# A change to a kernel

A Trainium2 kernel in Tile for eight cores. Each change is traced through the code before it is run; then its result is given, and at the end why.

## The inputs

From the reference program:

~~~python
kernel_name = 'mk_pixart_seq_d1_seqx_r2_87c654'
~~~

The reference program's inputs, by name, type and shape, before any split over the cores:

~~~text
x: bfloat16 [16, 224, 512]
cond_1024: bfloat16 [16, 512]
ctx_1024: bfloat16 [16, 750, 512]
L0_xcond_W_mod: bfloat16 [512, 3072]
L0_xcond_b_mod: bfloat16 [3072]
L0_xcond_W_qkv: bfloat16 [512, 1536]
L0_xcond_b_qkv: bfloat16 [1536]
L0_xcond_W_proj: bfloat16 [512, 512]
L0_xcond_b_proj: bfloat16 [512]
L0_xcond_W_qc: bfloat16 [512, 512]
L0_xcond_b_qc: bfloat16 [512]
L0_xcond_W_kvc: bfloat16 [512, 1024]
L0_xcond_b_kvc: bfloat16 [1024]
L0_xcond_W_cproj: bfloat16 [512, 512]
L0_xcond_b_cproj: bfloat16 [512]
L0_xcond_W_mlp1: bfloat16 [512, 2048]
L0_xcond_b_mlp1: bfloat16 [2048]
L0_xcond_W_mlp2: bfloat16 [2048, 512]
L0_xcond_b_mlp2: bfloat16 [512]
~~~

## The kernel

This version passes the check below.

~~~python
import concourse.bass as bass
import concourse.tile as tile
from concourse import mybir
from concourse.masks import make_identity
from concourse.replica_groups import get_cc_xor_peer_info
BF = mybir.dt.bfloat16
F32 = mybir.dt.float32
AF = mybir.ActivationFunctionType
OP = mybir.AluOpType
PRE = "L0_xcond_"
R8 = ("core_a", "core_b", "hbm")
GROUPS = [list(range(8))]
N = 224
S = 750
KT = 125
HD = 32
SC = HD ** -0.5
def input_shard_spec():
    return {
        "x": (R8, None, None),
        "ctx_1024": (R8, None, None),
        PRE + "W_mod": (None, R8),
        PRE + "b_mod": (R8,),
    }
def kernel(tc, ins, outs):
    nc = tc.nc
    out = outs[0]
    w = {k[len(PRE):]: v for k, v in ins.items() if k.startswith(PRE)}
    x_in, c_in, ctx_in = ins["x"], ins["cond_1024"], ins["ctx_1024"]
    V, A, G, T = nc.vector, nc.scalar, nc.gpsimd, nc.tensor
    ET = mybir.EngineType
    with tc.tile_pool(name="per", bufs=1) as P, \
            tc.tile_pool(name="ov", bufs=1) as OV, \
            tc.tile_pool(name="wk", bufs=2) as K, \
            tc.tile_pool(name="pt", bufs=1) as PTP, \
            tc.psum_pool(name="psS", bufs=2) as psS, \
            tc.psum_pool(name="psO", bufs=1) as psO, \
            tc.psum_pool(name="psD", bufs=3) as psD:
        gated = []
        def load(dst, src, gate=True):
            i = nc.sync.dma_start(out=dst, in_=src)
            if gate:
                gated.append(i)
        c16 = OV.tile([16, 512], BF, name="c16", offset=49152)
        load(c16[:], c_in[:, :], False)
        Wmod = OV.tile([128, 4, 384], BF, name="Wmod", offset=49152 + 1024)
        load(Wmod[:], w["W_mod"][:, :].rearrange("(kc p) n -> p kc n", p=128), False)
        rows = P.tile([32, 128], BF, name="rows")
        rmod = P.tile([3, 128], BF, name="rmod")
        r128 = lambda ap: ap.rearrange("(r p) -> r p", p=128)
        A.dma_start(out=rmod[:], in_=r128(w["b_mod"][:]))
        A.dma_start(out=rows[0:4, :], in_=r128(w["b_qkv"][0:512]))
        A.dma_start(out=rows[4:8, :], in_=r128(w["b_qkv"][1024:1536]))
        A.dma_start(out=rows[8:12, :], in_=r128(w["b_qc"][:]))
        A.dma_start(out=rows[12:16, :], in_=r128(w["b_kvc"][512:1024]))
        A.dma_start(out=rows[16:32, :], in_=r128(w["b_mlp1"][:]))
        ctx_sb = [[OV.tile([KT, 3, 512], BF, name=f"ctx{b}{h}", offset=6144 * b + 3072 * h) for h in range(2)] for b in range(2)]
        def load_ctx(b, h, gate):
            load(ctx_sb[b][h][:], ctx_in[b, :, :].rearrange("(p t) d -> p t d", t=6)[:, 3 * h:3 * h + 3, :], gate)
        x_sb = [P.tile([128, 2, 512], BF, name=f"x_sb{b}") for b in range(2)]
        def load_x(b, gate):
            load(x_sb[b][:, 0, :], x_in[b, 0:128, :], gate)
            load(x_sb[b][:, 1, :], x_in[b, 96:224, :], gate)
        def wload(name, c0, c1, offset=None, gate=True):
            kin = w[name].shape[0] // 128
            if offset is None:
                t = P.tile([128, kin, c1 - c0], BF, name=f"w_{name}{c0}")
            else:
                t = OV.tile([128, kin, c1 - c0], BF, name=f"w_{name}{c0}", offset=offset)
            load(t[:], w[name][:, c0:c1].rearrange("(kc p) n -> p kc n", p=128), gate)
            return t
        load_x(0, False)
        load_ctx(0, 0, False)
        Wkc = wload("W_kvc", 0, 512, 24576, False)
        load_ctx(0, 1, False)
        Wqk = OV.tile([128, 4, 1024], BF, name="Wqk", offset=32768)
        for c0 in (0, 512):
            load(Wqk[:, :, c0:c0 + 512], w["W_qkv"][:, c0:c0 + 512].rearrange("(kc p) n -> p kc n", p=128))
        Wv = wload("W_qkv", 1024, 1536, 32768 + 8192)
        Wvc = wload("W_kvc", 512, 1024, 24576 + 4096)
        load_x(1, True)
        Wproj = wload("W_proj", 0, 512)
        brow = P.tile([128, 3, 512], BF, name="brow")
        for i, n in enumerate(("b_proj", "b_cproj", "b_mlp2")):
            load(brow[:, i, :], w[n][:].partition_broadcast(128))
        Wqc = wload("W_qc", 0, 512)
        load_ctx(1, 0, True)
        load_ctx(1, 1, True)
        Wcproj = wload("W_cproj", 0, 512)
        Wm1 = wload("W_mlp1", 0, 2048)
        Wm2 = wload("W_mlp2", 0, 512)
        ident = P.tile([128, 128], BF, name="ident")
        make_identity(nc, ident[:])
        mhalf = P.tile([128, 4], F32, name="mhalf")
        V.memset(mhalf[:], -0.5)
        ones = P.tile([128, 1], BF, name="ones")
        V.memset(ones[:], 1.0)
        flag = P.tile([1, 1], mybir.dt.int32, name="flag")
        rdall = P.tile([128, 16, 8], F32, name="rdall")
        tasks, avail = [], {}
        def add(name, cost, needs, fn, lat=0, **eng):
            tasks.append((name, cost, needs, fn, lat, eng))
        zeros = []
        def zero(name, needs, fn, lat=0, **eng):
            zeros.append((name, 0, needs, fn, lat, eng))
        clk = {"pe": 0, "act": 0, "dve": 0, "pool": 0, "open": 0}
        def run_tasks():
            todo = zeros + tasks
            zeros.clear()
            tasks.clear()
            while todo:
                best = None
                for i, (name, cost, needs, fn, lat, eng) in enumerate(todo):
                    if any(n not in avail for n in needs) or lat < 0 and name[-1] == "_" and clk["open"] > 1:
                        continue
                    t = max([avail[n] for n in needs], default=0)
                    if best is None or t < best[0]:
                        best = (t, i)
                    if t <= clk["pe"] + (250 if name[0] == "A" else 0):
                        best = (t, i)
                        break
                assert best is not None, [x[0] for x in todo][:5]
                name, cost, needs, fn, lat, eng = todo.pop(best[1])
                clk["pe"] = max(clk["pe"], best[0]) + cost
                fn()
                if name[-1] == "_" and name[:3] != "pp1":
                    clk["open"] += 1
                if name + "_" in avail and name[:3] != "pp1":
                    clk["open"] -= 1
                if name == "m2000" or name == "m2010":
                    clk["open"] += 1
                if name == "m2007" or name == "m2017":
                    clk["open"] -= 1
                end = clk["pe"]
                for e in ("dve", "act", "pool"):
                    if eng.get(e):
                        clk[e] = max(clk[e], clk["pe"] + 150) + eng[e]
                        end = max(end, clk[e] + 150)
                if "chain" in eng:
                    e, c = eng["chain"]
                    clk[e] = max(clk[e], end) + c
                    end = clk[e] + 150
                avail.setdefault(name, end + lat)
        def rstd_nmr(mv, n, np_, part=0, made=None):
            if part == 2:
                V.scalar_tensor_tensor(out=made[1][:np_], in0=mv[:np_, :, 0], scalar=-1.0, in1=made[0][:np_], op0=OP.mult, op1=OP.mult)
                return made
            ve = K.tile([128, n], F32, name="ve", tag=f"ve{n}", bufs=4)
            rs = K.tile([128, n], F32, name="rs", tag=f"rs{n}", bufs=6)
            nm = K.tile([128, n], F32, name="nm", tag=f"nm{n}", bufs=6)
            V.tensor_scalar(out=ve[:np_], in0=mv[:np_, :, 1], scalar1=1e-6, scalar2=None, op0=OP.add)
            G.tensor_tensor(out=rs[:np_], in0=ve[:np_], in1=mhalf[:np_, :n], op=OP.pow)
            if part == 1:
                return rs, nm
            V.scalar_tensor_tensor(out=nm[:np_], in0=mv[:np_, :, 0], scalar=-1.0, in1=rs[:np_], op0=OP.mult, op1=OP.mult)
            return rs, nm
        def stats(src, mv, i, np_):
            st = K.tile([128, 6], F32, name="st", tag="st", bufs=6)
            V.bn_stats(st[:np_], src)
            V.bn_aggr(mv[:np_, i, :], st[:np_])
        lns = {}
        def ln_a(key, srcs):
            n = len(srcs)
            mv = K.tile([128, n, 2], F32, name="mv", tag=f"mv{n}", bufs=4)
            sts = [K.tile([128, 6], F32, name="st", tag="st", bufs=6) for _ in srcs]
            for i, src in enumerate(srcs):
                V.bn_stats(sts[i][:], src)
            for i in range(n):
                V.bn_aggr(mv[:, i, :], sts[i][:])
            lns[key] = (mv, srcs, rstd_nmr(mv, n, 128, 1))
        def ln_b(key):
            mv, srcs, made = lns.pop(key)
            n = len(srcs)
            rs = made[0]
            res = []
            for i, src in enumerate(srcs):
                xn = K.tile([128, 512], BF, name="xn", tag="xn", bufs=4)
                V.tensor_scalar(out=xn[:], in0=src, scalar1=mv[:, i, 0:1], scalar2=rs[:, i:i + 1], op0=OP.subtract, op1=OP.mult)
                res.append(xn)
            return res
        pTs = {}
        LO = (0, 96)
        WD = (96, 128)
        def transp_tile(xn, t, key):
            if t == 0:
                pTs[key] = psD.tile([128, 4, N], BF, name="pT", tag="d")
            for kc in range(4):
                T.transpose(pTs[key][:, kc, LO[t]:LO[t] + WD[t]], xn[:, kc * 128:(kc + 1) * 128], ident[:, 0:WD[t]])
            return pTs[key]
        st_ = {}
        def mod_a():
            pt = psD.tile([128, 4, 16], BF, name="pst", tag="d")
            for kc in range(4):
                T.transpose(pt[:, kc, :], c16[:, kc * 128:(kc + 1) * 128], ident[:16, :16])
            st_["x"] = [K.tile([128, 6], F32, name="st", tag="st", bufs=6) for _ in range(2)]
            V.bn_stats(st_["x"][0][:], x_sb[0][:, 0, :])
            th = K.tile([128, 4, 16], F32, name="th", tag="th", bufs=1)
            A.activation(th[:], pt[:], AF.Tanh, scale=0.5)
            sT = P.tile([128, 4, 16], BF, name="sT")
            V.scalar_tensor_tensor(out=sT[:], in0=th[:], scalar=1.0, in1=pt[:], op0=OP.add, op1=OP.mult)
            st_["sT"] = sT
        vecT = P.tile([128, 32], F32, name="vecT")
        bq, bv, bqc, bvc, bm1 = (vecT[:, a:b] for a, b in ((0, 4), (4, 8), (8, 12), (12, 16), (16, 32)))
        mod_src = P.tile([128, 8, 3, 2], F32, name="mod_src")
        modT = P.tile([128, 8, 6], F32, name="modT")
        modS = P.tile([128, 24, 2], F32, name="modS")
        modB = P.tile([128, 24, 2], BF, name="modB")
        vecB = P.tile([128, 32], BF, name="vecB")
        bm1h = P.tile([128, 16], F32, name="bm1h")
        sc1 = P.tile([128, 2, 4, 2], F32, name="sc1")
        def mod_v():
            pv = psD.tile([128, 32], BF, name="psv", tag="d")
            T.transpose(pv[:], rows[:], ident[:32, :32])
            V.tensor_copy(vecT[:], pv[:])
            A.copy(vecB[:], pv[:])
            V.tensor_scalar(out=bm1h[:], in0=vecT[:, 16:32], scalar1=0.5, scalar2=None, op0=OP.mult)
        def mod_b():
            pm = psD.tile([128, 3, 16], F32, name="psm", tag="d")
            pb = psD.tile([128, 4], BF, name="psb", tag="d")
            T.transpose(pb[:, 0:3], rmod[:], ident[:3, :3])
            bmod = K.tile([128, 3], F32, name="bmod", tag="bmod", bufs=1)
            V.tensor_copy(bmod[:], pb[:, 0:3])
            V.bn_stats(st_["x"][1][:], x_sb[0][:, 1, :])
            for m in range(3):
                for kc in range(4):
                    T.matmul(pm[:, m, :], lhsT=Wmod[:, kc, m * 128:(m + 1) * 128], rhs=st_["sT"][:, kc, :], start=kc == 0, stop=kc == 3)
            for m in range(3):
                li = V.tensor_scalar(out=mod_src[:, :, m, :], in0=pm[:, m, :].rearrange("p (d b) -> p d b", b=2),
                                     scalar1=0.5, scalar2=bmod[:, m:m + 1], op0=OP.mult, op1=OP.add)
            st_["mvx"] = K.tile([128, 2, 2], F32, name="mvx", tag="mvx", bufs=1)
            for t in range(2):
                V.bn_aggr(st_["mvx"][:, t, :], st_["x"][t][:])
            for g_ in gated:
                tc.add_manual_dep(g_.ins, li.ins.name, mybir.DependencyInfo(mybir.DependencyClass.Sync, mybir.DependencyReason.DATA), reason="the exchange goes first")
            with tc.collective(replica_groups=GROUPS, shared_outs=[modT[:]], sems=1) as cc:
                inc = cc.remote_dma_broadcast_einops(modT[:], mod_src[:].rearrange("p d m b -> p d (m b)"),
                                                     remote_sem=cc.sems[0], rearrange="R P S F -> S P R F")
                cc.wait_inc(cc.sems[0], inc, acquire=[modT[:]])
        def mod_c():
            V.tensor_copy(modS[:], modT[:].rearrange("p r (m b) -> p (r m) b", b=2))
            V.tensor_scalar(out=sc1[:, 0], in0=modS[:, 4:8, :], scalar1=1.0, scalar2=None, op0=OP.add)
            V.tensor_scalar(out=sc1[:, 1], in0=modS[:, 16:20, :], scalar1=1.0, scalar2=None, op0=OP.add)
            G.tensor_copy(modB[:], modS[:])
        def modulate(pT, dst, b, si, shift0, act):
            for kc in range(4):
                if kc in act:
                    A.activation(dst[:, kc, :], pT[:, kc, :], AF.Identity, bias=modS[:, shift0 + kc, b:b + 1], scale=sc1[:, si, kc, b:b + 1])
                else:
                    V.tensor_scalar(out=dst[:, kc, :], in0=pT[:, kc, :], scalar1=sc1[:, si, kc, b:b + 1],
                                    scalar2=modS[:, shift0 + kc, b:b + 1], op0=OP.mult, op1=OP.add)
        x1 = [[P.tile([128, 512], F32, name=f"x1{b}{t}") for t in range(2)] for b in range(2)]
        gate_a = [P.tile([128, 512], BF, name=f"ga{b}") for b in range(2)]
        gate_m = [P.tile([128, 512], BF, name=f"gm{b}") for b in range(2)]
        Wpg = [P.tile([128, 4, 512], BF, name=f"Wpg{b}") for b in range(2)]
        bp = P.tile([128, 2, 512], F32, name="bp")
        gbm = [P.tile([128, 512], F32, name=f"gbm{b}") for b in range(2)]
        def row_bcast(cols, dst):
            pg = psD.tile([128, 512], F32, name="pg", tag="d")
            for kc in range(4):
                T.matmul(pg[:, kc * 128:(kc + 1) * 128], lhsT=cols[:, kc:kc + 1].broadcast_to([128, 128]), rhs=ident[:], start=True, stop=True)
            A.copy(dst, pg[:])
        def vproj(bvcol, W, i):
            pb = psD.tile([128, 512], F32, name="pb", tag="d")
            for kc in range(4):
                T.matmul(pb[:], lhsT=bvcol[:, kc:kc + 1].broadcast_to([128, 128]), rhs=W[:, kc, :], start=kc == 0, stop=kc == 3)
            V.tensor_tensor(out=bp[:, i, :], in0=pb[:], in1=brow[:, i, :], op=OP.add)
        def gate_task(b):
            V.tensor_tensor(out=Wpg[b][:], in0=Wproj[:], in1=gate_a[b][:].unsqueeze(1).broadcast_to([128, 4, 512]), op=OP.mult)
        def x1_init(b):
            gb = gbm[b]
            G.tensor_tensor(out=gb[:], in0=gate_a[b][:], in1=bp[:, 0, :], op=OP.mult)
            for t in range(2):
                G.tensor_tensor(out=x1[b][t][:], in0=x_sb[b][:, t, :], in1=gb[:], op=OP.add)
        ctxT = [OV.tile([128, 4, S], BF, name=f"ctxT{b}", offset=12288 + 6016 * b) for b in range(2)]
        kcT = [P.tile([128, 4, S], BF, name=f"kcT{b}") for b in range(2)]
        vc = [P.tile([KT, 6, 16, 33], BF, name=f"vc{b}") for b in range(2)]
        cns = {}
        def ctx_stats(b, h):
            mv = K.tile([128, 3, 2], F32, name="mvc", tag="mvc", bufs=4)
            sts = [K.tile([128, 6], F32, name="st", tag="st", bufs=6) for _ in range(3)]
            for j in range(3):
                V.bn_stats(sts[j][:KT], ctx_sb[b][h][:, j, :])
            for j in range(3):
                V.bn_aggr(mv[:KT, j, :], sts[j][:KT])
            return mv
        def ctx_apply(b, h, rn):
            rs, nm = rn
            for j in range(3):
                t = h * 3 + j
                cn = K.tile([128, 512], BF, name="cn", tag="cn", bufs=6)
                if b == 0 and j == 1:
                    A.activation(cn[:KT], ctx_sb[b][h][:, j, :], AF.Identity, bias=nm[:KT, j:j + 1], scale=rs[:KT, j:j + 1])
                else:
                    e = V if (b, j) in ((0, 0), (1, 2)) else G
                    e.tensor_scalar(out=cn[:KT], in0=ctx_sb[b][h][:, j, :], scalar1=rs[:KT, j:j + 1], scalar2=nm[:KT, j:j + 1], op0=OP.mult, op1=OP.add)
                cns[b, t] = cn
        def ctx_norm(b):
            for h in range(2):
                ctx_apply(b, h, rstd_nmr(ctx_stats(b, h), 3, KT))
        def ctx_T(b, t):
            pT = psD.tile([128, 4, 128], BF, name="pcT", tag="d")
            for kc in range(4):
                T.transpose(pT[:, kc, 0:KT], cns[b, t][:KT, kc * 128:(kc + 1) * 128], ident[:KT, :KT])
            (A.copy if t % 2 == 0 else V.tensor_copy)(ctxT[b][:, :, t * KT:(t + 1) * KT], pT[:, :, 0:KT])
        part = {}
        def ctx_k(b, m, hf, half):
            if half != 1:
                part["k", b, m, hf] = psD.tile([128, 375], F32, name="pk", tag="d")
            pk = part["k", b, m, hf]
            for kc in ((0, 1), (2, 3), (0, 1, 2, 3))[half]:
                T.matmul(pk[:], lhsT=Wkc[:, kc, m * 128:(m + 1) * 128], rhs=ctxT[b][:, kc, hf * 375:(hf + 1) * 375], start=kc == 0, stop=kc == 3)
            if half:
                A.copy(kcT[b][:, m, hf * 375:(hf + 1) * 375], pk[:])
        def ctx_v(b, t, half):
            if half == 0:
                part["v", b, t] = psD.tile([KT, 512], F32, name="pvv", tag="d")
            pv_ = part["v", b, t]
            for kc in (2 * half, 2 * half + 1):
                T.matmul(pv_[:], lhsT=ctxT[b][:, kc, t * KT:(t + 1) * KT], rhs=Wvc[:, kc, :], start=kc == 0, stop=kc == 3)
            if half:
                (A.copy if b == 0 or t % 2 else V.tensor_copy)(vc[b][:, t, :, 0:32], pv_[:].rearrange("p (h d) -> p h d", d=32))
        hT = [OV.tile([128, 4, N], BF, name=f"hT{b}", offset=45056 + 1792 * b) for b in range(2)]
        qT = [P.tile([128, 4, N], BF, name=f"qT{b}") for b in range(2)]
        kT = [P.tile([128, 4, N], BF, name=f"kT{b}") for b in range(2)]
        v1 = [P.tile([112, 2, 16, 33], BF, name=f"v1{b}") for b in range(2)]
        xns = {}
        def x_T(b, t):
            pT = transp_tile(xns[b, t], t, ("x", b))
            if t == 1:
                modulate(pT, hT[b], b, 0, 0, ())
        def proj_T(dst, W, col0, src, bias, mp):
            pq = psD.tile([128, 2, N], F32, name="pq", tag="d")
            for j in range(2):
                c0 = col0 + (mp * 2 + j) * 128
                for kc in range(4):
                    T.matmul(pq[:, j, :], lhsT=W[:, kc, c0:c0 + 128], rhs=src[:, kc, :], start=kc == 0, stop=kc == 3)
            if bias is None:
                A.copy(dst[:, mp * 2:mp * 2 + 2, :], pq[:])
            else:
                V.tensor_tensor(out=dst[:, mp * 2:mp * 2 + 2, :], in0=pq[:],
                                in1=bias[:, mp * 2:mp * 2 + 2].unsqueeze(2).broadcast_to([128, 2, N]), op=OP.add)
        def self_v(b, t):
            pv_ = psD.tile([112, 512], F32, name="pv1", tag="d")
            for kc in range(4):
                T.matmul(pv_[:], lhsT=hT[b][:, kc, t * 112:(t + 1) * 112], rhs=Wv[:, kc, :], start=kc == 0, stop=kc == 3)
            A.copy(v1[b][:, t, :, 0:32], pv_[:].rearrange("p (h d) -> p h d", d=32))
        qcT = [P.tile([128, 4, N], BF, name=f"qcT{b}") for b in range(2)]
        operands = {("s", b): (qT[b], kT[b], v1[b], 112, 2) for b in range(2)}
        operands.update({("c", b): (qcT[b], kcT[b], vc[b], KT, 6) for b in range(2)})
        ats, pos = {}, {}
        def normalise(po, at, g, rd):
            V.reciprocal(rd.rearrange("p (t h) -> p t h", h=4), po[:, :, :, 32])
            V.tensor_tensor(out=at[:, :, g * 128:(g + 1) * 128].rearrange("p t (h d) -> p t h d", d=32), in0=po[:, :, :, 0:32],
                            in1=rd.rearrange("p (t h) -> p t h", h=4).unsqueeze(3).broadcast_to([128, 2, 4, 32]), op=OP.mult)
        def at_tile(kind, b):
            ats[kind, b] = K.tile([128, 2, 512], BF, name="at", tag="at")
            return ats[kind, b]
        def scores(kind, b, g, r, hps=(0, 1)):
            q, k, vv, kt, nkt = operands[kind, b]
            sp = {hp: psS.tile([128, 2, 512], F32, name="sp", tag="sp") for hp in hps}
            for c in range(2):
                for hp in hps:
                    for h in (2 * hp, 2 * hp + 1):
                        T.matmul(sp[hp][:kt, h % 2, c * N:(c + 1) * N],
                                 lhsT=k[h * 32:(h + 1) * 32, g, (2 * r + c) * kt:(2 * r + c + 1) * kt],
                                 rhs=q[h * 32:(h + 1) * 32, g, :], start=True, stop=True)
            pts = {}
            for hp in hps:
                PT = PTP.tile([128, 2, 2 * N], BF, name="PT", tag="PT", bufs=4)
                A.activation(PT[:kt], sp[hp][:kt, :, 0:2 * N], AF.Exp, scale=SC)
                pts[hp] = PT
            return pts
        def values(kind, b, g, r, pts, hps=(0, 1)):
            q, k, vv, kt, nkt = operands[kind, b]
            first = r == 0 and hps[0] == 0
            if first:
                pos[0] = psO.tile([128, 2, 4, 33], F32, name="po", tag="po")
                if g == 0:
                    at_tile(kind, b)
            po = pos[0]
            for hp in hps:
                for h in (2 * hp, 2 * hp + 1):
                    for c in range(2):
                        for t in range(2):
                            T.matmul(po[:, t, h, :], lhsT=pts[hp][:kt, h % 2, c * N + t * 96:c * N + t * 96 + 128],
                                     rhs=vv[:, 2 * r + c, g * 4 + h, :], start=first,
                                     stop=(r == nkt // 2 - 1 and c == 1), skip_group_check=True)
                            first = False
            if r == nkt // 2 - 1 and hps[-1] == 1:
                normalise(po, ats[kind, b], g, rdall[:, (4 if kind == "c" else 0) + b * 8 + g, :])
                clk["dve"] = max(clk["dve"], clk["pe"] + 200) + 520
                avail[f"at{kind}{b}{g}"] = clk["dve"] + 150
        def range_count():
            rd = rdall[:].rearrange("p a b -> p (a b)")
            lo = K.tile([128, 128], BF, name="lo", tag="lo", bufs=1)
            ok = K.tile([128, 128], BF, name="ok", tag="ok", bufs=1)
            cnt = K.tile([128, 1], F32, name="cnt", tag="cnt", bufs=1)
            cb = K.tile([128, 1], BF, name="cb", tag="cb", bufs=1)
            V.tensor_scalar(out=lo[:], in0=rd, scalar1=1e-30, scalar2=None, op0=OP.is_ge)
            V.scalar_tensor_tensor(out=ok[:], in0=rd, scalar=1e20, in1=lo[:], op0=OP.is_le, op1=OP.mult)
            V.tensor_reduce(out=cnt[:], in_=ok[:], op=OP.add, axis=mybir.AxisListType.X)
            V.tensor_copy(cb[:], cnt[:])
            cbs[0] = cb
        cbs = {}
        def range_check():
            cb = cbs[0]
            pf = psD.tile([1, 1], F32, name="pf", tag="d")
            T.matmul(pf[:], lhsT=cb[:], rhs=ones[:], start=True, stop=True)
            V.tensor_scalar(out=flag[:], in0=pf[:], scalar1=-1.0, scalar2=16384.0, op0=OP.mult, op1=OP.add)
        def safe_attention(kind, b):
            q, k, vv, kt, nkt = operands[kind, b]
            at = at_tile(kind, b)
            nb = 1 if kind == "s" else 2
            w = kt * nkt // nb
            for g in range(4):
                po = psO.tile([128, 2, 4, 33], F32, name="po", tag="po")
                first = True
                for h in range(4):
                    for t in range(2):
                        sp = psS.tile([128, 2, 512], F32, name="sps", tag="sp")
                        for j in range(nb):
                            T.matmul(sp[:, j, 0:w], lhsT=q[h * 32:(h + 1) * 32, g, t * 96:t * 96 + 128],
                                     rhs=k[h * 32:(h + 1) * 32, g, j * w:(j + 1) * w], start=True, stop=True)
                        mx = K.tile([128, 1], F32, name="mx", tag="mx")
                        V.tensor_reduce(out=mx[:], in_=sp[:, 0:nb, 0:w], op=OP.max, axis=mybir.AxisListType.XY)
                        V.tensor_scalar(out=mx[:], in0=mx[:], scalar1=-SC, scalar2=None, op0=OP.mult)
                        pr = OV.tile([128, 750], BF, name="pr", offset=4096)
                        A.activation(pr[:, 0:kt * nkt].rearrange("p (j c) -> p j c", j=nb), sp[:, 0:nb, 0:w], AF.Exp, bias=mx[:, 0:1], scale=SC)
                        pt = psD.tile([128, 6, 128], BF, name="ptr", tag="d")
                        for c in range(nkt):
                            T.transpose(pt[:kt, c, :], pr[:, c * kt:(c + 1) * kt], ident[:])
                        PT = PTP.tile([128, 6, 128], BF, name="PTs", tag="PT", bufs=4)
                        V.tensor_copy(PT[:kt, 0:nkt, :], pt[:kt, 0:nkt, :])
                        for c in range(nkt):
                            T.matmul(po[:, t, h, :], lhsT=PT[:kt, c, :], rhs=vv[:, c, g * 4 + h, :], start=first, stop=c == nkt - 1, skip_group_check=True)
                            first = False
                normalise(po, at, g, rdall[:, g, :])
        def recompute():
            for b in range(2):
                x1_init(b)
                G.tensor_tensor(out=gbm[b][:], in0=gate_m[b][:], in1=brow[:, 2, :], op=OP.mult)
                safe_attention("s", b)
                for g in range(4):
                    at_T("s", b, g)
                for t in range(2):
                    mid_proj(b, t, 0)
                    mid_proj(b, t, 1)
                    mid_norm(b, t)
                    mid_add(b, t)
                    mid_T(b, t)
                for mp in range(2):
                    proj_T(qcT[b], Wqc, 0, qns[b], bqc, mp)
                safe_attention("c", b)
                for g in range(4):
                    at_T("c", b, g)
                for t in range(2):
                    post_proj(b, t, 0)
                    post_proj(b, t, 1)
                    post_norm(b, t)
                    post_add(b, t)
                    post_T(b, t)
                for mp in range(8):
                    mlp1(b, mp)
                    if b == 0:
                        cubic0(mp)
                        gelu0(mp)
            for t in range(2):
                for q in range(8):
                    mlp2(t, q)
                mlp_out(t)
        def add_attention(kind, b, after):
            rounds = operands[kind, b][4] // 2
            hold = {}
            n = rounds * 4
            for i in range(n + 1):
                g, r = divmod(i, rounds)
                needs = list(after) if i == 0 else []
                if i < n:
                    needs += [f"q{kind}{b}{g // 2}"] + ([f"ks{b}{g // 2}"] if kind == "s" else [f"kc{b}{g}", f"kc{b}{g}a"])
                if i:
                    needs += [f"E{kind}{b}{i - 1}"]
                    rp = (i - 1) % rounds
                    needs += [f"v{kind}{b}{2 * rp}", f"v{kind}{b}{2 * rp + 1}"]
                def fn(i=i, g=g, r=r, hps=(0, 1)):
                    if i < n:
                        hold.setdefault(i, {}).update(scores(kind, b, g, r, hps))
                        for hp in hps:
                            clk["act"] = max(clk["act"], clk["pe"] - 200 * len(hps) * (i > 0) + 150) + 800
                            avail[f"E{kind}{b}{i}" + "x" * (hp == 0)] = clk["act"] + 100
                    if i:
                        gp, rp = divmod(i - 1, rounds)
                        values(kind, b, gp, rp, hold[i - 1], hps)
                name = f"A{kind}{b}{i}"
                if (kind, b) == ("c", 1) and i >= 5:
                    half = 250 * (i < n) + 230
                    add(name + "x", half, [x if x != f"E{kind}{b}{i - 1}" else x + "x" for x in needs], lambda fn=fn: fn(hps=(0,)))
                    add(name, half, needs + [name + "x"], lambda fn=fn: fn(hps=(1,)))
                else:
                    add(name, 450 * (i < n) + 400 * (i > 0), needs, fn, 0)
            return [f"A{kind}{b}{n}"]
        aTs, qns = {}, {}
        def at_T(kind, b, g):
            if g == 0:
                aTs[kind, b] = K.tile([128, 4, N], BF, name="aT", tag="aT")
            pT = psD.tile([128, N], BF, name="paT", tag="d")
            at = ats[kind, b]
            for t in range(2):
                T.transpose(pT[:, LO[t]:LO[t] + WD[t]], at[:, t, g * 128:(g + 1) * 128], ident[:, 0:WD[t]])
            V.tensor_copy(aTs[kind, b][:, g, :], pT[:])
        def out_proj(key, aT, W, dst, t, half):
            if half == 0:
                part[key] = psD.tile([128, 512], F32, name="pp", tag="d") if key[:2] != ("p", 1) else psS.tile([128, 2, 512], F32, name="pps", tag="sp")[:, 0]
            pp = part[key]
            for kc in ((0, 1, 2), (3,))[half]:
                T.matmul(pp[:, :], lhsT=aT[:, kc, t * 96:t * 96 + 128], rhs=W[:, kc, :], start=kc == 0, stop=kc == 3)
            if half:
                V.tensor_tensor(out=dst[:], in0=pp[:, :], in1=dst[:], op=OP.add)
        def mid_proj(b, t, half):
            out_proj(("m", b, t), aTs["s", b], Wpg[b], x1[b][t], t, half)
            if half:
                ln_a(("m", b, t), [x1[b][t][:]])
        def mid_norm(b, t):
            xns["m", b, t], = ln_b(("m", b, t))
        def mid_add(b, t):
            G.tensor_tensor(out=x1[b][t][:], in0=x1[b][t][:], in1=bp[:, 1, :], op=OP.add)
        def mid_T(b, t):
            pT = transp_tile(xns["m", b, t], t, ("m", b))
            if t == 1:
                qns[b] = K.tile([128, 4, N], BF, name="qn", tag="qn")
                V.tensor_copy(qns[b][:], pT[:])
        h2T = [P.tile([128, 4, N], BF, name=f"h2T{b}") for b in range(2)]
        hid = [OV.tile([128, 16, N], BF, name=f"hid{b}", offset=32768 + 7168 * b) for b in range(2)]
        def gatem_task(b):
            row_bcast(modB[:, 20:24, b], gate_m[b][:])
            G.tensor_tensor(out=gbm[b][:], in0=gate_m[b][:], in1=brow[:, 2, :], op=OP.mult)
        def post_proj(b, t, half):
            out_proj(("p", b, t), aTs["c", b], Wcproj, x1[b][t], t, half)
            if half:
                ln_a(("p", b, t), [x1[b][t][:]])
        def post_norm(b, t):
            xns["p", b, t], = ln_b(("p", b, t))
        def post_add(b, t):
            G.tensor_tensor(out=x1[b][t][:], in0=x1[b][t][:], in1=gbm[b][:], op=OP.add)
        def post_T(b, t):
            pT = transp_tile(xns["p", b, t], t, ("p", b))
            if t == 1:
                modulate(pT, h2T[b], b, 1, 12, ())
        def mlp1(b, mp):
            if b:
                ph = psS.tile([128, 2, 512], F32, name="ph", tag="sp")[:, 0]
            else:
                ph = psD.tile([128, 512], F32, name="ph0", tag="d")
            for j in range(2):
                m = mp * 2 + j
                for kc in range(4):
                    T.matmul(ph[:, j * N:(j + 1) * N], lhsT=Wm1[:, kc, m * 128:(m + 1) * 128], rhs=h2T[b][:, kc, :], start=kc == 0, stop=kc == 3)
            if b:
                for j in range(2):
                    m = mp * 2 + j
                    A.activation(hid[b][:, m, :], ph[:, j * N:(j + 1) * N], AF.Gelu_apprx_tanh, bias=bm1[:, m:m + 1])
                return
            xh = OV.tile([128, 2, N], F32, name="xh", offset=1792 * (mp % 4))
            u = OV.tile([128, 2, N], F32, name="u", offset=1792 * (4 + mp % 2))
            V.scalar_tensor_tensor(out=xh[:], in0=ph[:, 0:2 * N].rearrange("p (j n) -> p j n", j=2), scalar=0.5,
                                   in1=bm1h[:, mp * 2:mp * 2 + 2].unsqueeze(2).broadcast_to([128, 2, N]), op0=OP.mult, op1=OP.add)
            G.tensor_tensor(out=u[:], in0=xh[:], in1=xh[:], op=OP.mult)
            xus[mp] = xh, u
        xus = {}
        def cubic0(mp):
            xh, u = xus[mp]
            V.scalar_tensor_tensor(out=u[:], in0=u[:], scalar=0.25 / 0.044715, in1=xh[:], op0=OP.add, op1=OP.mult)
        def gelu0(mp):
            xh, u = xus.pop(mp)
            A.activation(u[:], u[:], AF.Tanh, scale=8 * 0.044715 * 0.7978845608028654)
            V.scalar_tensor_tensor(out=hid[0][:, 2 * mp:2 * mp + 2, :], in0=u[:], scalar=1.0, in1=xh[:], op0=OP.add, op1=OP.mult)
        PIECES = ((0, 0, 0, 512), (0, 1, 0, 512), (1, 0, 0, 256), (1, 0, 256, 256), (1, 1, 0, 256), (1, 1, 256, 256))
        ys = [OV.tile([128, cw], BF, name=f"ys{i}", offset=49152 + 2048 * b + 1024 * t + 2 * c0) for i, (b, t, c0, cw) in enumerate(PIECES)]
        pys = {}
        def mlp2(i, q):
            b, t, c0, cw = PIECES[i]
            if q == 0:
                pys[i] = psD.tile([128, cw], F32, name="py", tag="d")
            for kc in range(q * 2, q * 2 + 2):
                T.matmul(pys[i][:], lhsT=hid[b][:, kc, t * 96:t * 96 + 128], rhs=Wm2[:, kc, c0:c0 + cw], start=kc == 0, stop=kc == 15)
        def mlp_out(i):
            b, t, c0, cw = PIECES[i]
            yt = OV.tile([128, cw], F32, name=f"yt{i}", offset=47104 + 4 * c0)
            V.tensor_tensor(out=yt[:], in0=pys[i][:], in1=gate_m[b][:, c0:c0 + cw], op=OP.mult)
            V.tensor_tensor(out=ys[i][:], in0=yt[:], in1=x1[b][t][:, c0:c0 + cw], op=OP.add)
        avail.update(mod=10500, L_wkc=7500, L_wqk=10900, L_wk=12400, L_wv=13600, L_wvc=15200, L_x1=16000, L_wp=17600, L_br=18800, L_wqc=20400,
                     L_ctx1=22700, L_wcp=24300, L_wm=37000, xn0=10000)
        def add_mid(b):
            for g in range(4):
                add(f"aTs{b}{g}", 140, [f"ats{b}{g}"], lambda g=g: at_T("s", b, g), dve=200)
            for t in range(2):
                add(f"mp{b}{t}_", 790, [f"aTs{b}{g}" for g in range(4)] + [f"wpg{b}"], lambda t=t: mid_proj(b, t, 0), -10**6)
            for t in range(2):
                add(f"mp{b}{t}", 265, [f"aTs{b}3", f"mp{b}{t}_", f"x1i{b}", "bp1"], lambda t=t: mid_proj(b, t, 1), 200, dve=1550, chain=("pool", 505))
                zero(f"mn{b}{t}", [f"mp{b}{t}"], lambda t=t: mid_norm(b, t), dve=520)
                zero(f"mx{b}{t}", [f"mn{b}{t}"], lambda t=t: mid_add(b, t), pool=1107)
            for t in range(2):
                add(f"mT{b}{t}", 270, [f"mn{b}{t}"] + [f"mT{b}0"] * t, lambda t=t: mid_T(b, t), dve=480 * t)
            for mp in range(2):
                add(f"qc{b}{mp}", 920, [f"mT{b}0", f"mT{b}1", "L_wqc"], lambda mp=mp: proj_T(qcT[b], Wqc, 0, qns[b], bqc, mp), dve=535)
        def add_post(b):
            for g in range(4):
                add(f"aTc{b}{g}", 140, [f"atc{b}{g}"], lambda g=g: at_T("c", b, g), dve=200)
            for t in range(2):
                add(f"pp{b}{t}_", 790, [f"aTc{b}{g}" for g in range(4 - b)] + ["Ac112"] * b + [f"gm{b}", "L_wcp"], lambda t=t: post_proj(b, t, 0), -10**6)
            for t in range(2):
                add(f"pp{b}{t}", 265, [f"aTc{b}3", f"pp{b}{t}_"], lambda t=t: post_proj(b, t, 1), 200, dve=1550, chain=("pool", 505))
                zero(f"pn{b}{t}", [f"pp{b}{t}"], lambda t=t: post_norm(b, t), dve=520)
                zero(f"px{b}{t}", [f"pn{b}{t}"], lambda t=t: post_add(b, t), pool=1107)
            for t in range(2):
                add(f"pT{b}{t}", 270, [f"pn{b}{t}"] + [f"pT{b}0"] * t, lambda t=t: post_T(b, t), dve=1220 * t)
        def add_qkv(b):
            for t in range(2 * b):
                add(f"xT{b}{t}", 270, ["xn0" if b == 0 else "x_norm1", "mod"] + [f"xT{b}0"] * t, lambda t=t: x_T(b, t), dve=1220 * t)
            h = [f"xT{b}0", f"xT{b}1"]
            for mp in range(2):
                add(f"qs{b}{mp}", 920, h + ["L_wqk"], lambda mp=mp: proj_T(qT[b], Wqk, 0, hT[b], bq, mp), dve=535)
                add(f"ks{b}{mp}", 920, h + ["L_wk"], lambda mp=mp: proj_T(kT[b], Wqk, 512, hT[b], None, mp), act=430)
                if mp == 0:
                    for t in range(2):
                        add(f"vs{b}{t}", 1050, h + ["L_wv"], lambda t=t: self_v(b, t), act=500)
        def add_ctx_T(b):
            for t in range(6):
                add(f"cT{b}{t}", 270, ["cn00" if b == 0 else f"cn1{t // 3}"], lambda t=t: ctx_T(b, t), **({"act": 468} if t % 2 == 0 else {"dve": 325}))
        def add_k(b, ms, hfs):
            for m in ms:
                for hf in hfs:
                    nm = f"kc{b}{m}" if hf else f"kc{b}{m}a"
                    add(nm + "_", 385, [f"cT{b}{t}" for t in range(3 * hf, 3 * hf + 3)] + ["L_wkc"], lambda m=m, hf=hf: ctx_k(b, m, hf, 0), -10**6)
                    add(nm, 385, [nm + "_"], lambda m=m, hf=hf: ctx_k(b, m, hf, 1), act=370)
        def add_v(b):
            for t in range(6):
                add(f"vc{b}{t}_", 525, [f"cT{b}{t}", "L_wvc"], lambda t=t: ctx_v(b, t, 0), -10**6)
                add(f"vc{b}{t}", 525, [f"vc{b}{t}_"], lambda t=t: ctx_v(b, t, 1), **({"act": 500} if b == 0 or t % 2 else {"dve": 600}))
        with tc.manual_schedule(engines={ET.PE, ET.Activation, ET.DVE, ET.Pool}):
            mod_a()
            mod_b()
            rnx = rstd_nmr(st_["mvx"], 2, 128, 1)
            for b in range(2):
                G.memset(v1[b][:, :, :, 32:33], 1.0)
                G.memset(vc[b][:, :, :, 32:33], 1.0)
            mvc = K.tile([128, 3, 2], F32, name="mvc", tag="mvc", bufs=4)
            stc = [K.tile([128, 6], F32, name="st", tag="st", bufs=6) for _ in range(3)]
            V.bn_stats(stc[0][:KT], ctx_sb[0][0][:, 0, :])
            for t in range(2):
                xn = K.tile([128, 512], BF, name="xn", tag="xn", bufs=4)
                V.tensor_scalar(out=xn[:], in0=x_sb[0][:, t, :], scalar1=st_["mvx"][:, t, 0:1], scalar2=rnx[0][:, t:t + 1], op0=OP.subtract, op1=OP.mult)
                xns[0, t] = xn
            for t in range(2):
                pTx = transp_tile(xns[0, t], t, ("x", 0))
            for j in (1, 2):
                V.bn_stats(stc[j][:KT], ctx_sb[0][0][:, j, :])
            for j in range(3):
                V.bn_aggr(mvc[:KT, j, :], stc[j][:KT])
            rnc = rstd_nmr(mvc, 3, KT, 1)
            mod_c()
            modulate(pTx, hT[0], 0, 0, 0, ())
            rstd_nmr(mvc, 3, KT, 2, rnc)
            ctx_apply(0, 0, rnc)
            for t in range(3):
                ctx_T(0, t)
            clk["pe"] = 12000
            avail["xT00"] = avail["xT01"] = 12200
            mvc1 = ctx_stats(0, 1)
            rnc1 = rstd_nmr(mvc1, 3, KT, 1)
            avail["cs00"] = 17300
            zero("cn00", ["cs00"], lambda: ctx_apply(0, 1, rstd_nmr(mvc1, 3, KT, 2, rnc1)), 100, dve=400, act=707, pool=741)
        with tc.manual_schedule(engines={ET.PE, ET.Activation}):
            after = []
            for kind, b in (("s", 0), ("s", 1), ("c", 0), ("c", 1)):
                after = add_attention(kind, b, after)
            for kind, b in (("s", 0), ("s", 1), ("c", 0), ("c", 1)):
                (add_mid if kind == "s" else add_post)(b)
            for t in range(3):
                avail[f"cT0{t}"] = 14000
            add("vec", 60, [], mod_v, dve=100)
            add_qkv(0)
            add("ga0", 300, ["mod", "L_wp"], lambda: row_bcast(modB[:, 8:12, 0], gate_a[0][:]), act=500)
            add("bp0", 1050, ["L_wp", "L_br"], lambda: vproj(vecB[:, 4:8], Wproj, 0), dve=602)
            add_qkv(1)
            add("ga1", 300, ["mod", "L_wp"], lambda: row_bcast(modB[:, 8:12, 1], gate_a[1][:]), act=500)
            add("bp1", 1050, ["L_wcp", "L_br"], lambda: vproj(vecB[:, 12:16], Wcproj, 1), dve=602)
            add_k(0, range(4), (0,))
            for t in range(3, 6):
                add(f"cT0{t}", 270, ["cn00"], lambda t=t: ctx_T(0, t), **({"act": 468} if t % 2 == 0 else {"dve": 325}))
            for b in range(2):
                zero(f"wpg{b}", [f"ga{b}", "L_wp"], lambda b=b: gate_task(b), dve=1135)
            zero("x_stat1", ["L_x1"], lambda: ln_a(("x", 1), [x_sb[1][:, t, :] for t in range(2)]), 100, dve=1500, chain=("pool", 664))
            def xn1():
                xns[1, 0], xns[1, 1] = ln_b(("x", 1))
            zero("x_norm1", ["x_stat1"], xn1, dve=750)
            for b in range(2):
                zero(f"x1i{b}", ["bp0", f"ga{b}"], lambda b=b: x1_init(b), pool=3320)
            cst = {}
            def cs(h):
                mv = ctx_stats(1, h)
                cst[h] = mv, rstd_nmr(mv, 3, KT, 1)
            def cn(h):
                mv, made = cst[h]
                ctx_apply(1, h, rstd_nmr(mv, 3, KT, 2, made))
            zero("cs10", ["L_ctx1"] + ["As14"], lambda: cs(0), 100, dve=2230, chain=("pool", 824))
            zero("cn10", ["cs10"], lambda: cn(0), dve=400, pool=1500)
            zero("cs11", ["cn10"] + ["As14"], lambda: cs(1), 100, dve=2230, chain=("pool", 824))
            zero("cn11", ["cs11"], lambda: cn(1), dve=400, pool=1500)
            add("gm0", 300, ["mod", "L_br", "x1i0", "Ac00"], lambda: gatem_task(0), act=500, pool=1107)
            add("gm1", 300, ["mod", "L_br", "x1i1", "Ac00"], lambda: gatem_task(1), act=500, pool=1107)
            add_k(0, range(2), (1,))
            add_v(0)
            add_k(0, range(2, 4), (1,))
            add_ctx_T(1)
            add_k(1, range(1), (0, 1))
            add_v(1)
            add_k(1, range(1, 4), (0, 1))
            zero("chk0", ["Ac112", "pT11"], range_count, dve=600)
            add("chk", 30, ["chk0"], range_check, dve=100)
            for mp in range(8):
                add(f"m10{mp}", 920, ["pT00", "pT01", "L_wm"], lambda mp=mp: mlp1(0, mp), 100, dve=600, chain=("pool", 1100))
                zero(f"h0{mp}c", [f"m10{mp}"], lambda mp=mp: cubic0(mp), 100, dve=600)
                zero(f"h0{mp}", [f"h0{mp}c"], lambda mp=mp: gelu0(mp), 100, act=500, chain=("dve", 600))
            for t in range(2):
                for q in range(8):
                    add(f"m20{t}{q}", 525, [f"h0{q}"] + [f"m20{t}{q - 1}"] * (q > 0) + ["Ac112"] * t, lambda t=t, q=q: mlp2(t, q), -10**6)
                zero(f"y0{t}", [f"m20{t}7", "pT11"], lambda t=t: mlp_out(t), dve=1200)
            for mp in range(8):
                add(f"m11{mp}", 920, ["pT10", "pT11", "Ac112"], lambda mp=mp: mlp1(1, mp), act=670 + (1300 if mp == 0 else 0))
            run_tasks()
        def finish():
            with tc.manual_schedule(engines={ET.PE, ET.Activation}):
                every = OV.tile([128, 16384], BF, name="every", offset=0)
                for i in (2, 3, 4, 5):
                    for q in range(8):
                        mlp2(i, q)
                    mlp_out(i)
            parts = [every[:, (2 * b + t) * 4096 + 8 * c0:(2 * b + t) * 4096 + 8 * (c0 + cw)].rearrange("p (r c) -> p r c", r=8)
                     for b, t, c0, cw in PIECES]
            oview = out[:, :, :].rearrange("(r b) n d -> b n r d", b=2)
            with tc.collective(replica_groups=GROUPS, shared_outs=[every[:]], sems=6) as cc:
                for arm in tc.SwitchCoreId([ET.Pool, ET.SP]):
                    r = arm.logical % 8
                    if r:
                        p = get_cc_xor_peer_info(arm.logical, r, node_id_4=arm.node_id_4)
                        for i, (b, t, c0, cw) in enumerate(PIECES):
                            cc.remote_dma(parts[i][32 * t:, r, :], ys[i][32 * t:, :], remote_sem=cc.sems[i], pid=p.peer_pid,
                                          routing_id=p.peer_routing_id, dma_engine_mask=p.peer_dma_mask)
                    else:
                        cc.wait_entry_barrier(synchronizes=[every[:]])
                        n = 0
                        for s in range(1, 8):
                            p = get_cc_xor_peer_info(arm.logical + s, s, node_id_4=arm.node_id_4)
                            n += bin(p.peer_dma_mask).count("1")
                        for i, (b, t, c0, cw) in enumerate(PIECES):
                            rows_ = slice(0, 128) if t == 0 else slice(128, 224)
                            nc.sync.dma_start(out=oview[b, rows_, 0, c0:c0 + cw], in_=ys[i][32 * t:, :])
                            cc.wait_inc(cc.sems[i], n, acquire=[parts[i]])
                            nc.sync.dma_start(out=oview[b, rows_, 1:8, c0:c0 + cw], in_=parts[i][32 * t:, 1:8, :])
        bad = nc.values_load(flag[0:1, 0:1], min_val=0, max_val=16384)
        with tc.If(bad < 1, preferred_fallthrough_block=True) as safe:
            finish()
        with safe.Else():
            recompute()
            finish()
~~~

## The check

Each version is built for the chip and then run in the instruction-level simulator with its race detector on. The run must end, and the outputs must be finite and agree with the reference within bounds. A version can fail by a data race, a semaphore race, a deadlock, NaN or inf, wrong values, a read of memory that it has not written, or a refusal by the build. The simulator fills memory that was never written with NaN and refuses most reads of bytes that still belong to an earlier tile. Tile gives a tile its slot at its first write; tiles of one tag take their slots in the order in which the code first writes them, while other ready work may be reordered; a deadlock over slots is found when the kernel is built.

## Change 1, to the kernel above

~~~diff
--- before.py
+++ after.py
@@ -389,7 +389,7 @@
             if r == nkt // 2 - 1 and hps[-1] == 1:
                 normalise(po, ats[kind, b], g, rdall[:, (4 if kind == "c" else 0) + b * 8 + g, :])
                 clk["dve"] = max(clk["dve"], clk["pe"] + 200) + 520
-                avail[f"at{kind}{b}{g}"] = clk["dve"] + 150
+                avail[f"at{kind}{b}{g}"] = clk["dve"] + (1400 if g < 3 else 300)
         def range_count():
             rd = rdall[:].rearrange("p a b -> p (a b)")
             lo = K.tile([128, 128], BF, name="lo", tag="lo", bufs=1)
@@ -669,7 +669,7 @@
             rnc1 = rstd_nmr(mvc1, 3, KT, 1)
             avail["cs00"] = 17300
             zero("cn00", ["cs00"], lambda: ctx_apply(0, 1, rstd_nmr(mvc1, 3, KT, 2, rnc1)), 100, dve=400, act=707, pool=741)
-        with tc.manual_schedule(engines={ET.PE, ET.Activation}):
+        with tc.manual_schedule(engines={ET.PE, ET.Activation, ET.DVE, ET.Pool}):
             after = []
             for kind, b in (("s", 0), ("s", 1), ("c", 0), ("c", 1)):
                 after = add_attention(kind, b, after)
~~~

### Trace

1. Hunk one alters the number put in `avail[f"at{kind}{b}{g}"]`: `clk["dve"] + 1400` for g 0 to 2 and `+ 300` for g 3, where it was `+ 150`. It is host bookkeeping and touches no buffer; it only moves where `run_tasks` emits `aTs`/`aTc` and their followers. Hunk two adds DVE and Pool to the engine set of the second `tc.manual_schedule`, so their streams there follow emission order. Tags xn, cn, st, at, aT, d and the OV offsets are touched indirectly.

2. Can the later number leave a task unready for ever? `needs` tests only `n not in avail`, and the key is still written, in `values`. The keys `at{kind}{b}{g}` appear as before, so `assert best is not None` does not fire on that account. The emission order shifts, while each name still follows its needs.

3. Data edges first. With four engines in emission order, any edge points from an earlier emitted instruction to a later one. `mid_norm` on DVE needs `rs` from `G.tensor_tensor(... op=OP.pow)`, emitted in `ln_a` before it; `mid_add` on Pool follows `mid_norm`. No cycle can be built from data alone. Slots remain: a first write emitted ahead of the last read of the tile it replaces would now block its whole engine.

4. st, six slots: `ctx_stats` writes three and aggregates all three in the same call; `ln_a` does likewise with one or two. No open st tile crosses a task. mv1 (4) and rs1 (6) serve m00, m01, m10, m11, then p tiles, and the readers `mn` precede the p tiles by needs.

5. xn, four slots: writes run x00, x01, x10, x11, m00, m01, m10, m11, p00. m00 replaces x00, transposed in the first block. m10 replaces x10, read by `xT10`; s1 attention needs `qs10`, which needs `xT10`. p00 replaces m00, read by `mT00`, and `Ac00` needs `qc00`. Dependencies close these.

6. cn, six slots: `cn10` replaces tiles 0 to 2, whose `ctx_T` calls are in block one. `cn11` replaces 3 to 5, read by `cT03..05`. Are those emitted first? `cn11` waits for `cs11`, after `cn10`, after `As14`; the reads come due after `cn00`, itself due at about 17300, while `As14` falls more than ten microseconds later. Timing closes this, not a need.

7. at and aT, two slots each: c0 replaces s0. The first c0 write follows `Ac00`, which needs `qc00`, `mT0*`, `mp0*` and `aTs00..03`. c1 replaces s1 through the same chain. Hunk one delays `aTs` but cannot break it.

8. Tag d, three banks: the DVE or ACT reader is emitted in the same function, except for split tiles. `clk["open"] > 1` stops a third `_` task. A pT opened at t=0 is finished by t=1 and can be the third. The bank count is not altered, though hunk one moves the order slightly; the printed lines show no concrete fourth tile.

9. OV overlays are the tightest place. `xh` uses `offset=1792 * (mp % 4)`, `u` uses `4 + mp % 2`. m104 writes xh on DVE over xh of mp 0, last read by `gelu0(0)`, also on DVE. If m104 is emitted before `h00`, DVE waits on itself. From the end of m100: DVE +750, Pool chain from 900 to 2000, `h00c` at 2250, `h00` at about 3250. Five back-to-back m10 tasks would start m104 at +2760, too early.

10. Are they back to back? m100 needs `pT00`, after c0, so c1 attention is in progress, and A tasks stand first in the list. A round costs PE 850 to 960 and ACT 1600, so about one m10 fits per round and m104 starts several microseconds after m100. Zeros lead the list, so `h00` goes as soon as due. A spill of m103..m107 past `Ac112` would restore the danger, but `aTc13`, pp1 and pT1 tasks also fall there.

11. u: m102 on Pool waits for `gelu0(0)`. DVE work before `h00` includes `xh(2)` and `cubic0(0)`, neither needing `u(2)`; `h02c` is due later than `h00`. Pool stalls, then resumes.

12. Other overlays: hid0 replaces Wqk, whose reads precede s1 attention; xh replaces ctx tiles, last read by `cn10`, well before `pT00`. The instructions are the same, so operands stay legal and values unchanged. Races are closed by tracked dependencies.

13. Forecast: a pass is likelier. The riskiest access is the xh rewrite at m104, kept behind `gelu0(0)` by the list order and the interleaved c1 rounds, on estimated timing only. If it fails, a build-time slot deadlock is the likely form.

Verdict before the run: it passes the check (chance of passing: 68 in 100).

### Result

The version passed the check.

## Why change 1 passed

A near version deadlocked:

~~~text
concourse.bass_interp.DeadlockException: Deadlock detected!
Tile u_2070 (needed by I-2072, InstTensorTensor from kernel.py::566) is waiting for a slot of tag 'offset=7168 bytes=1792 bufs=1 align_bytes=32' of pool 'ov' (bufs=1); all of that tag's slots are held by u_1978.
Tile xh_2154 (needed by I-2156, InstTensorScalarPtr from kernel.py::564) is waiting for a slot of tag 'offset=3584 bytes=1792 bufs=1 align_bytes=32' of pool 'ov' (bufs=1); all of that tag's slots are held by xh_1977.
If the tiles on a line above must be live at the same time, raise bufs= for their tag or give some of them another tag.
[cut]
~~~

From that version to this one:

~~~diff
--- before.py
+++ after.py
@@ -390,5 +390,5 @@
                 normalise(po, ats[kind, b], g, rdall[:, (4 if kind == "c" else 0) + b * 8 + g, :])
                 clk["dve"] = max(clk["dve"], clk["pe"] + 200) + 520
-                avail[f"at{kind}{b}{g}"] = clk["dve"] + 150
+                avail[f"at{kind}{b}{g}"] = clk["dve"] + (1400 if g < 3 else 300)
         def range_count():
             rd = rdall[:].rearrange("p a b -> p (a b)")
~~~

The easiest place to break is the DVE order over the overlay `xh = OV.tile([128, 2, N], F32, name="xh", offset=1792 * (mp % 4))`. With DVE and Pool in the manual schedule, their streams follow emission order, but no `needs` entry puts `h0{mp}` ahead of `m10{mp+4}`. Only the times in `avail` and `clk` and the order of the list do.

The near version kept `clk["dve"] + 150`. Its message names offset 3584, which is mp % 4 = 2, held by xh_1977, and offset 7168, an even mp, held by u_1978. Of the scheduled tasks only `m102` and `m106` write xh at 3584, so xh_1977 is that of mp 2 and xh_2154 that of mp 6; by the neighbouring numbers u_1978 is that of mp 2 and u_2070 that of mp 4. DVE then stood at the xh write of `m106`, while the last reader of the old xh, the final operation of `gelu0(2)`, was queued behind it on DVE. Pool stood at the u write of mp 4 for the same release.

`clk["dve"] + (1400 if g < 3 else 300)` delays the tasks that need each `at`, and the list then comes out in an order that releases the tiles first. The exact new order is not printed and was not recounted. The rule, that a first write takes the slot and tiles of one tag follow code order, comes from the stated check; the two waits come from the message, and that the reader lay behind the xh write follows from DVE running in emission order.

On a chip. No chip run of this version is shown, and a pass in the simulator leaves that open.

The trace in hindsight. The forecast was right. Steps 9 and 10 decided it: the overlay and mechanism named there are those of the near version's deadlock.

Step 13 is false in "the xh rewrite at m104": the message's offset 3584 is mp % 4 = 2, so the pair that broke is `m106` over mp 2. Step 12 is false in "whose reads precede s1 attention": `qs11` and `ks11` read Wqk too and are needed only from `As12`.

Step 10 rested on a guess, "about one m10 fits per round"; its own figures leave 640 to 750 of a 1600 round for a 920 task. Its doubt about "a spill of m103..m107" covers the index that broke, though whether `m106` lay past `Ac112` is not printed; the result settles it for this order only. Step 6 also rested on timing. Step 9's 2250 and 2760 recount correctly; its 3250 holds for an otherwise idle DVE, and with the back-to-back m10 tasks counted `h00` comes due at 4360, which makes the danger larger.

To carry over. When a change puts more engines under a manual order built from estimated times, list every overlay reuse whose last reader and next writer share an engine, and check for each index, not only the first, whether a need or merely an estimate puts the reader first.
